# A change to a kernel

A Trainium2 kernel in Tile for eight cores. Each change is traced through the code before it is run; then its result is given, and at the end why.

## The inputs

From the reference program:

~~~python
kernel_name = 'mk_vit_tower_d1_tok_img256_r4_be659f'
~~~

The reference program's inputs, by name, type and shape, before any split over the cores:

~~~text
x: bfloat16 [16, 64, 128, 64]
L0_tok_W: bfloat16 [64, 1152]
L0_attn_Wk: bfloat16 [64, 64]
L0_attn_Wq: bfloat16 [64, 64]
L0_attn_Wv: bfloat16 [64, 64]
L0_attn_Wlr: bfloat16 [64, 1]
L0_attn_blr: bfloat16 [1]
L0_attn_Ws: bfloat16 [2, 64, 64]
L0_attn_bs: bfloat16 [2, 64]
L0_ffn_gate_w: bfloat16 [64, 16]
L0_ffn_gate_b: bfloat16 [16]
L0_ffn_w1: bfloat16 [16, 64, 128]
L0_ffn_w2: bfloat16 [16, 64, 128]
L0_ffn_w3: bfloat16 [16, 128, 64]
~~~

## The kernel

This version passes the check below.

~~~python
import math
import ml_dtypes
import numpy as np
from concourse import mybir
from concourse.kernels.custom_comms.operand import DstId, remote_transfer
from concourse.libnrt import (
    TRN2_NUM_CORES_PER_NODE as NODE,
    PhysicalAddress,
    get_dma_mask_from_physical,
    logical_to_physical_core_id,
)
BF = mybir.dt.bfloat16
F16 = mybir.dt.float16
F32 = mybir.dt.float32
ACT = mybir.ActivationFunctionType
OP = mybir.AluOpType
ENG = mybir.EngineType
LR = 0.001
WD = 0.01
EPS_ADAM = 1e-8
LN_EPS = 1e-5
GSCALE = (2.0 / 64.0) * 0.1 * 0.5
NE = 16
NU = 2 * NE
NSEL = 4
def input_shard_spec():
    return {"x": (("core_a", "core_b", "hbm"), None, None, None)}
def _to_first(node_id_4):
    phys = [logical_to_physical_core_id(lg, node_id_4, trn_type="TRN2") for lg in range(NODE)]
    plan = {}
    for lg, ps in enumerate(phys):
        pd = phys[lg - lg % 8]
        plan[ps] = (lg % 8, pd, get_dma_mask_from_physical(ps, pd), [
            get_dma_mask_from_physical(p, pd) for p in phys[lg - lg % 8 : lg - lg % 8 + 8]
        ])
    return plan
C_ID, C_CEN, C_J, C_DFT, C_TIE, C_END = 0, 128, 256, 384, 400, 416
def _consts():
    c = np.zeros((128, C_END), np.float32)
    c[:, C_ID : C_ID + 128] = np.eye(128)
    blk = np.kron(np.eye(2), np.ones((64, 64))) / 64.0
    c[:, C_CEN : C_CEN + 128] = np.eye(128) - blk
    c[:, C_J : C_J + 128] = blk
    for g in range(2):
        for f in range(9):
            for p in range(16):
                ang = 2.0 * math.pi * f * p / 16.0
                c[64 * g + f, C_DFT + p] = math.cos(ang) / 4.0
                c[64 * g + 9 + f, C_DFT + p] = -math.sin(ang) / 4.0
    c[:, C_TIE : C_TIE + 16] = -np.arange(16) * 2.0**-20
    return c.astype(np.float16)
def _sel():
    c = np.zeros((32, NSEL, 128), np.float32)
    for e in range(NSEL):
        for b in range(2):
            c[16 * b + e, e, 64 * b : 64 * b + 64] = 1.0
    return c.reshape(32, -1).astype(np.float16)
def kernel(tc, ins, outs):
    nc = tc.nc
    out = outs[0]
    x = ins["x"]
    W = ins["L0_tok_W"]
    Ws = ins["L0_attn_Ws"]
    consts_d = nc.inline_tensor(_consts(), name="consts_tab")
    sel_d = nc.inline_tensor(_sel(), name="sel_tab")
    V, S, P, T = nc.vector, nc.scalar, nc.gpsimd, nc.tensor
    H = [slice(0, 512), slice(512, 1024)]
    HALF = [slice(0, 64), slice(64, 128)]
    with (
        tc.sbuf_pool(name="const", bufs=1) as cp,
        tc.sbuf_pool(name="work", bufs=1) as wp,
        tc.sbuf_pool(name="rot", bufs=2) as rp,
        tc.manual_schedule(engines={ENG.PE, ENG.Activation, ENG.DVE, ENG.Pool}),
    ):
        def ct(shape, name, dt=BF):
            return cp.tile(shape, dt, name=name)
        wt = ct([128, 32, 64], "wt")
        cst = ct([128, C_END], "cst", F16)
        S.dma_start(out=cst[:], in_=consts_d[:, :])
        for g in range(2):
            nc.sync.dma_start(
                out=wt[64 * g : 64 * g + 18, :, :],
                in_=W[32 * g : 32 * g + 32, :].rearrange("d (r c) -> r d c", c=64),
            )
        xt = ct([128, 136, 64], "xt")
        xv = x.rearrange("b c t v -> (b c) t v")
        cuts = [0, 40, 72, 104, 128]
        for a, b in zip(cuts[:-1], cuts[1:]):
            nc.sync.dma_start(out=xt[:, a:b, :], in_=xv[:, a:b, :])
        wc = ct([128, 5, 64], "wc")
        wlr = ct([128, 1], "wlr")
        bsc = ct([128, 2], "bsc")
        blr = ct([128, 1], "blr")
        gw = ct([128, 16], "gw")
        gb = ct([128, 16], "gb")
        for b in range(2):
            S.dma_start(out=wc[HALF[b], 0, :], in_=ins["L0_attn_Wk"][:, :])
        S.preload_act_table_set("natural_log_exp_and_others")
        bdw = ct([128, 5, 128], "bdw")
        got = ct([128, 8, 512], "got")
        gotb = [ct([128, 8, 256], f"gotb{b}") for b in range(2)]
        junk = ct([128, 512], "junk")
        V.memset(junk[:].bitcast(mybir.dt.uint32), 0)
        P.memset(bdw[:], 0.0)
        for b in range(2):
            P.dma_start(out=wc[HALF[b], 3:5, :], in_=Ws.rearrange("l d e -> d l e"))
        for b in range(2):
            P.dma_start(out=wlr[HALF[b], :], in_=ins["L0_attn_Wlr"][:, :])
        for b in range(2):
            P.dma_start(out=wc[HALF[b], 2, :], in_=ins["L0_attn_Wv"][:, :])
        for b in range(2):
            P.dma_start(out=wc[HALF[b], 1, :], in_=ins["L0_attn_Wq"][:, :])
        for b in range(2):
            P.dma_start(out=bsc[HALF[b], :], in_=ins["L0_attn_bs"].rearrange("l d -> d l"))
        P.dma_start(
            out=blr[:], in_=ins["L0_attn_blr"].rearrange("(a o) -> a o", a=1).to_broadcast([128, 1])
        )
        for b in range(2):
            P.dma_start(out=gw[HALF[b], :], in_=ins["L0_ffn_gate_w"][:, :])
        P.dma_start(
            out=gb[:],
            in_=ins["L0_ffn_gate_b"].rearrange("(a e) -> a e", a=1).to_broadcast([128, 16]),
        )
        w1t = ct([128, NE, 128], "w1t")
        w2t = ct([128, NE, 128], "w2t")
        w3t = ct([128, NE, 64], "w3t")
        selt = ct([32, NSEL, 128], "selt", F16)
        def late_loads():
            P.dma_start(out=selt[:], in_=sel_d[:, :].rearrange("q (e m) -> q e m", m=128))
            for t, n in ((w1t, "L0_ffn_w1"), (w2t, "L0_ffn_w2")):
                for b in range(2):
                    P.dma_start(out=t[HALF[b], :, :], in_=ins[n].rearrange("e d h -> d e h"))
            P.dma_start(out=w3t[:], in_=ins["L0_ffn_w3"].rearrange("e h o -> h e o"))
        ident = cst[:, C_ID : C_ID + 128]
        cen = cst[:, C_CEN : C_CEN + 128]
        jmat = cst[:, C_J : C_J + 128]
        epsc = ct([128, 1], "epsc", F32)
        V.memset(epsc[:], LN_EPS)
        identb = ct([128, 128], "identb")
        V.tensor_copy(out=identb[:], in_=ident)
        nj = ct([128, 128], "nj")
        V.tensor_scalar_mul(out=nj[:], in0=jmat, scalar1=-1.0)
        i2 = ct([64, 128], "i2")
        V.tensor_copy(out=i2[:, 0:64], in_=ident[0:64, 0:64])
        V.tensor_copy(out=i2[:, 64:128], in_=ident[0:64, 0:64])
        weff = ct([128, 16, 64], "weff", F16)
        WkW1 = ct([128, 128], "WkW1")
        W2T = ct([128, 128], "W2T")
        WkT = ct([128, 128], "WkT")
        h16 = wp.tile([128, 1024], F16, name="h16")
        xn = wp.tile([128, 1024], F16, name="xn")
        q16 = wp.tile([128, 1024], F16, name="q16")
        qlo = wp.tile([128, 1024], F16, name="qlo")
        xq = wp.tile([128, 1024], F16, name="xq")
        s1q = wp.tile([128, 1024], F16, name="s1q")
        s2q = wp.tile([128, 1024], F16, name="s2q")
        hhi = wp.tile([128, 1024], F16, name="hhi")
        hlo = wp.tile([128, 1024], F16, name="hlo")
        xn2 = wp.tile([128, 1024], BF, name="xn2")
        with tc.psum_pool(name="pacc", bufs=1) as pacc:
            acc = [pacc.tile([128, 512], F32, name=f"acc{n}") for n in range(2)]
            with tc.psum_pool(name="pw", bufs=1) as pw:
                wps = [pw.tile([128, 512], F32, name=f"wps{g}") for g in range(2)]
                warm = pw.tile([128, 512], F32, name="warm")
                for _ in range(9):
                    T.matmul(warm[:], lhsT=junk[:, 0:128], rhs=junk[:], start=True, stop=True)
                for g in range(2):
                    for d in range(32):
                        for b in range(2):
                            T.matmul(
                                wps[g][HALF[b], 16 * d : 16 * d + 16],
                                lhsT=wt[64 * g : 64 * g + 18, d, :],
                                rhs=cst[64 * g : 64 * g + 18, C_DFT : C_DFT + 16],
                                start=True,
                                stop=True,
                                tile_position=(64 * g, 64 * b),
                            )
                for _ in range(3):
                    T.matmul(warm[:], lhsT=junk[:, 0:128], rhs=junk[:], start=True, stop=True)
                for g in range(2):
                    src = wps[g][:].rearrange("q (d p) -> q d p", p=16)
                    dst = weff[:, :, 32 * g : 32 * g + 32].rearrange("q p d -> q d p")
                    if g == 0:
                        V.tensor_copy(out=dst, in_=src)
                    else:
                        S.activation(out=dst, in_=src, func=ACT.Copy)
                def stage1(*qs, ps=range(16)):
                    for p in ps:
                        for b in range(2):
                            for q in qs:
                                n, k = divmod(q, 2)
                                o = 1 - b if n == 1 else b
                                t0 = 32 * q + p
                                T.matmul(
                                    acc[n][HALF[o], 256 * k : 256 * k + 256],
                                    lhsT=weff[HALF[b], p, :],
                                    rhs=xt[HALF[b], t0 : t0 + 25 : 8, :],
                                    start=(p == 0 and k == 0),
                                    stop=(p == 15),
                                    tile_position=(64 * b, 64 * o),
                                    skip_group_check=True,
                                )
                stage1(0)
                for b in range(2):
                    P.tensor_copy(out=bdw[HALF[b], :, HALF[b]], in_=wc[HALF[b], :, :])
                Wk, Wq, Wv, W1, W2 = (bdw[:, i, :] for i in range(5))
                wkv = ct([128, 128], "wkv", F16)
                P.tensor_sub(out=wkv[:], in0=Wk, in1=Wv)
                wlr_rep = ct([128, 128], "wlr_rep")
                P.memset(wlr_rep[:], 0.0)
                for b in range(2):
                    P.tensor_copy(
                        out=wlr_rep[HALF[b], HALF[b]], in_=wlr[HALF[b], :].to_broadcast([64, 64])
                    )
                bcol = ct([128, 2], "bcol", F32)
                P.tensor_copy(out=bcol[:], in_=bsc[:])
                hbcol = ct([128, 2], "hbcol", F32)
                P.tensor_scalar_mul(out=hbcol[:], in0=bsc[:], scalar1=0.5)
                hblr = ct([128, 1], "hblr", F32)
                P.tensor_scalar_mul(out=hblr[:], in0=blr[:], scalar1=0.5)
                late_loads()
                nbd = ct([128, 2, 128], "nbd", F16)
                P.memset(nbd[:], 0.0)
                k_tm = wp.tile([128, 8, 2, 65], BF, name="k_tm")
                x1_tm = wp.tile([128, 8, 2, 65], BF, name="x1_tm")
                P.memset(k_tm[:, :, :, 64:65], 1.0)
                P.memset(x1_tm[:, :, :, 64:65], 1.0)
                wdec = ct([128, 2, 65], "wdec", F32)
                P.tensor_scalar_mul(out=wdec[:, :, 0:64], in0=wc[:, 3:5, :], scalar1=1.0 - LR * WD)
                P.tensor_scalar_mul(out=wdec[:, :, 64], in0=bsc[:], scalar1=1.0 - LR * WD)
                bdg = ct([128, 32], "bdg")
                P.memset(bdg[:], 0.0)
                for b in range(2):
                    P.tensor_copy(out=bdg[HALF[b], 16 * b : 16 * b + 16], in_=gw[HALF[b], :])
                for b in range(2):
                    P.memset(gotb[b][:], 0.0)
                gbias = ct([128, 16], "gbias", F32)
                P.tensor_add(out=gbias[:], in0=gb[:], in1=cst[:, C_TIE : C_TIE + 16])
                def spin(t, k):
                    for _ in range(k):
                        T.matmul(t[:], lhsT=junk[:, 0:128], rhs=junk[:], start=True, stop=True)
                def center(n):
                    T.matmul(
                        acc[n][:], lhsT=nj[:], rhs=h16[:, H[n]], start=False, stop=True,
                        skip_group_check=True,
                    )
                    t = rp.tile([128, 512], F16, name="sq")
                    S.activation(out=t[:], in_=acc[n][:], func=ACT.Square)
                    return t
                def rstd(pv):
                    lv = rp.tile([128, 512], F32, name="lv")
                    S.activation(out=lv[:], in_=pv[:], func=ACT.Ln, bias=epsc[:])
                    rs = rp.tile([128, 512], F32, name="rs")
                    S.activation(out=rs[:], in_=lv[:], func=ACT.Exp, scale=-0.5)
                    return rs
                stage1(1, 2)
                V.tensor_copy(
                    out=xt[:, 128:136, :], in_=xt[:, 127:128, :].to_broadcast([128, 8, 64])
                )
                S.activation(out=h16[:, H[0]], in_=acc[0][:], func=ACT.Copy)
                stage1(3, ps=range(8))
                sq0 = center(0)
                stage1(3, ps=range(8, 13))
                pv0 = pw.tile([128, 512], F32, name="pv0")
                T.matmul(pv0[:], lhsT=jmat, rhs=sq0[:], start=True, stop=True)
                rs = rstd(pv0)
                stage1(3, ps=range(13, 16))
                V.tensor_copy(out=h16[:, H[1]], in_=acc[1][:])
                V.tensor_mul(out=xn[:, H[0]], in0=acc[0][:], in1=rs[:])
                tp = pw.tile([128, 2, 128], BF, name="tp", tag="wps1")
                T.transpose(tp[:, 0, :], Wk, identb)
                T.transpose(tp[:, 1, :], W2, identb)
                kk = pw.tile([128, 128], F32, name="kk")
                V.tensor_copy(out=WkT[:], in_=tp[:, 0, :])
                V.tensor_copy(out=W2T[:], in_=tp[:, 1, :])
                warm2 = pw.tile([128, 512], F32, name="warm2", tag="wps0")
                sq1 = center(1)
                spin(warm2, 2)
                T.matmul(kk[:], lhsT=WkT[:], rhs=W1, start=True, stop=True)
                V.tensor_copy(out=WkW1[:], in_=kk[:])
                pv1 = pw.tile([128, 512], F32, name="pv1", tag="pv0")
                T.matmul(pv1[:], lhsT=jmat, rhs=sq1[:], start=True, stop=True)
                spin(warm2, 4)
                rs = rstd(pv1)
                S.preload_act_table_set("silu_and_others")
                V.tensor_mul(out=xn[:, H[1]], in0=acc[1][:], in1=rs[:])
            with tc.psum_pool(name="pp", bufs=6) as pp:
                def mm(name, dt=F32):
                    if dt == BF:
                        return pp.tile([128, 8, 128], BF, name=name, tag="mm")
                    return pp.tile([128, 512], F32, name=name, tag="mm")
                x1 = wp.tile([128, 1024], BF, name="x1")
                gg = wp.tile([128, 1024], BF, name="gg")
                da1 = wp.tile([128, 1024], BF, name="da1")
                da2 = wp.tile([128, 1024], BF, name="da2")
                da1_tm = wp.tile([128, 8, 128], BF, name="da1_tm")
                da2_tm = wp.tile([128, 8, 128], BF, name="da2_tm")
                def two(name):
                    return [rp.tile([128, 512], BF, name=name) for _ in range(2)]
                s1, s2, th, d1, d2 = map(two, ("s1", "s2", "th", "d1", "d2"))
                def f_a1(n):
                    t = mm("a1")
                    T.matmul(t[:], lhsT=WkW1[:], rhs=xn[:, H[n]], start=True, stop=True)
                    return t
                def fwd1(n):
                    a1 = f_a1(n)
                    pk = mm("pk")
                    T.matmul(pk[:], lhsT=Wk, rhs=xn[:, H[n]], start=True, stop=True)
                    S.activation(out=s1[n][:], in_=a1[:], func=ACT.Silu, bias=bcol[:, 0:1])
                    V.tensor_add(out=x1[:, H[n]], in0=pk[:], in1=s1[n][:])
                def alr(n):
                    pl = mm("pl")
                    T.matmul(pl[:], lhsT=wlr_rep[:], rhs=xn[:, H[n]], start=True, stop=True)
                    S.activation(out=th[n][:], in_=pl[:], func=ACT.Tanh, bias=hblr[:], scale=0.5)
                def fwd2(n):
                    a2 = mm("a2")
                    T.matmul(a2[:], lhsT=W2, rhs=x1[:, H[n]], start=True, stop=True)
                    S.activation(out=s2[n][:], in_=a2[:], func=ACT.Silu, bias=bcol[:, 1:2])
                    return a2
                def dsilu(out_, a_, l):
                    S.activation(
                        out=out_[:], in_=a_[:], func=ACT.Derivative_silu, bias=bcol[:, l : l + 1]
                    )
                def ktm(n):
                    kt = mm("kt")
                    for j in range(4):
                        T.matmul(
                            kt[:, 128 * j : 128 * j + 128],
                            lhsT=xn[:, 512 * n + 128 * j : 512 * n + 128 * j + 128],
                            rhs=Wk, start=True, stop=True,
                        )
                    V.tensor_copy(
                        out=k_tm[:, 4 * n : 4 * n + 4, :, 0:64],
                        in_=kt[:].rearrange("q (j b d) -> q j b d", j=4, b=2),
                    )
                def pe_tr(src, n, name):
                    t = mm(name, BF)
                    for j in range(4):
                        T.transpose(
                            t[:, j, :], src[:, 512 * n + 128 * j : 512 * n + 128 * j + 128], identb
                        )
                    return t
                pes = []
                def err_a(n):
                    pe = mm("pe")
                    pes.append(pe)
                    T.matmul(pe[:], lhsT=wkv[:], rhs=xn[:, H[n]], start=True, stop=False)
                    T.matmul(pe[:], lhsT=identb, rhs=s1[n][:], start=False, stop=False)
                def err_b(n):
                    T.matmul(pes[n][:], lhsT=identb, rhs=s2[n][:], start=False, stop=True)
                    V.scalar_tensor_tensor(
                        out=gg[:, H[n]], in0=th[n][:], scalar=1.0, in1=pes[n][:],
                        op0=OP.add, op1=OP.mult,
                    )
                def x1tm(n):
                    t = pe_tr(x1, n, "xtr")
                    V.tensor_copy(
                        out=x1_tm[:, 4 * n : 4 * n + 4, :, 0:64],
                        in_=t[:, 0:4, :].rearrange("q j (b d) -> q j b d", b=2),
                    )
                def back1(n):
                    pd = mm("pd")
                    T.matmul(pd[:], lhsT=identb, rhs=gg[:, H[n]], start=True, stop=False)
                    T.matmul(pd[:], lhsT=W2T[:], rhs=da2[:, H[n]], start=False, stop=True)
                    V.tensor_mul(out=da1[:, H[n]], in0=pd[:], in1=d1[n][:])
                mine = wp.tile([64, 2, 65], BF, name="mine")
                def grad(l, xx, dd):
                    pg = mm("pg")
                    for i in range(16):
                        j, b = divmod(i, 2)
                        T.matmul(
                            pg[0:64, 0:65], lhsT=dd[:, j, HALF[b]], rhs=xx[:, j, b, :],
                            start=(i == 0), stop=(i == 15),
                        )
                    V.tensor_copy(out=mine[:, l, :], in_=pg[0:64, 0:65])
                fwd1(0)
                fwd1(1)
                alr(0)
                err_a(0)
                alr(1)
                a2_0 = fwd2(0)
                ktm(0)
                a2_1 = fwd2(1)
                S.preload_act_table_set("derivative_silu_and_others")
                ktm(1)
                err_a(1)
                err_b(0)
                err_b(1)
                dsilu(d2[0], a2_0, 1)
                dsilu(d2[1], a2_1, 1)
                x1tm(0)
                a1 = f_a1(0)
                dsilu(d1[0], a1, 0)
                V.tensor_mul(out=da2[:, H[0]], in0=gg[:, H[0]], in1=d2[0][:])
                a1 = f_a1(1)
                dsilu(d1[1], a1, 0)
                x1tm(1)
                V.tensor_mul(out=da2[:, H[1]], in0=gg[:, H[1]], in1=d2[1][:])
                def da2tm(n):
                    t = pe_tr(da2, n, "tda")
                    S.activation(
                        out=da2_tm[:, 4 * n : 4 * n + 4, :], in_=t[:, 0:4, :], func=ACT.Copy
                    )
                def da1tm(n):
                    t = pe_tr(da1, n, "tda")
                    V.tensor_copy(out=da1_tm[:, 4 * n : 4 * n + 4, :], in_=t[:, 0:4, :])
                back1(0)
                da2tm(0)
                back1(1)
                da2tm(1)
                da1tm(0)
                da1tm(1)
                grad(1, x1_tm, da2_tm)
                grad(0, k_tm, da1_tm)
                S.preload_act_table_set("silu_and_others")
                every = wp.tile([64, 8, 130], BF, name="every")
                with tc.collective(
                    replica_groups=[list(range(8))], shared_outs=[every[:]], sems=1
                ) as cc:
                    (recv,) = cc.sems
                    inc = cc.remote_dma_broadcast_einops(
                        every[:], mine[:].rearrange("p l c -> p (l c)"), remote_sem=recv,
                        repeat="R p f -> S p R f",
                    )
                    cc.wait_inc(recv, inc, acquire=[every[:]])
                pqs = []
                for n in range(2):
                    pq = mm("pq")
                    pqs.append(pq)
                    T.matmul(pq[:], lhsT=Wq, rhs=xn[:, H[n]], start=True, stop=True)
                    S.activation(out=q16[:, H[n]], in_=pq[:], func=ACT.Copy)
                    V.tensor_sub(out=qlo[:, H[n]], in0=pq[:], in1=q16[:, H[n]])
                def spinm(k):
                    t = mm("warm")
                    spin(t, k)
                spinm(2)
                nb = wp.tile([128, 2], F32, name="nb")
                for l in range(2):
                    pgs = mm("pgs")
                    for r in range(8):
                        for b in range(2):
                            T.matmul(
                                pgs[HALF[b], 0:64],
                                lhsT=every[:, r, 65 * l : 65 * l + 64],
                                rhs=identb[0:64, 0:64],
                                start=(r == 0), stop=(r == 7),
                            )
                    for r in range(8):
                        T.matmul(
                            pgs[:, 64:65], lhsT=i2[:], rhs=every[:, r, 65 * l + 64 : 65 * l + 65],
                            start=(r == 0), stop=(r == 7),
                        )
                    gab = rp.tile([128, 65], F32, name="gab")
                    S.activation(out=gab[:], in_=pgs[:, 0:65], func=ACT.Abs)
                    V.tensor_scalar_add(out=gab[:], in0=gab[:], scalar1=EPS_ADAM / GSCALE)
                    V.reciprocal(out=gab[:], in_=gab[:])
                    gs = rp.tile([128, 65], F32, name="gs")
                    V.tensor_mul(out=gs[:], in0=pgs[:, 0:65], in1=gab[:])
                    for b in range(2):
                        s_ = HALF[b]
                        V.scalar_tensor_tensor(
                            out=nbd[s_, l, s_], in0=gs[s_, 0:64], scalar=-LR,
                            in1=wdec[s_, l, 0:64], op0=OP.mult, op1=OP.add,
                        )
                    V.scalar_tensor_tensor(
                        out=nb[:, l : l + 1], in0=gs[:, 64:65], scalar=-LR,
                        in1=wdec[:, l, 64:65], op0=OP.mult, op1=OP.add,
                    )
                def r1(n):
                    a1 = mm("qa1")
                    T.matmul(a1[:], lhsT=nbd[:, 0, :], rhs=q16[:, H[n]], start=True, stop=True)
                    S.activation(out=s1q[:, H[n]], in_=a1[:], func=ACT.Silu, bias=nb[:, 0:1])
                    V.tensor_add(out=xq[:, H[n]], in0=q16[:, H[n]], in1=s1q[:, H[n]])
                def r2(n):
                    a2 = mm("qa2")
                    T.matmul(a2[:], lhsT=nbd[:, 1, :], rhs=xq[:, H[n]], start=True, stop=True)
                    S.activation(out=s2q[:, H[n]], in_=a2[:], func=ACT.Silu, bias=nb[:, 1:2])
                for t in (q16, qlo):
                    for n in range(2):
                        T.matmul(
                            acc[n][:], lhsT=cen, rhs=t[:, H[n]], start=False, stop=True,
                            skip_group_check=True,
                        )
                r1(0)
                r1(1)
                spinm(2)
                r2(0)
                r2(1)
                for t in (s1q, s2q):
                    for n in range(2):
                        T.matmul(
                            acc[n][:], lhsT=cen, rhs=t[:, H[n]], start=False, stop=True,
                            skip_group_check=True,
                        )
                S.preload_act_table_set("natural_log_exp_and_others")
                sqs = []
                for n in (1, 0):
                    if n == 1:
                        V.tensor_copy(out=hhi[:, H[0]], in_=acc[0][:])
                        V.tensor_sub(out=hlo[:, H[0]], in0=acc[0][:], in1=hhi[:, H[0]])
                    sq2 = rp.tile([128, 512], F16, name="sq")
                    sqs.insert(0, sq2)
                    S.activation(out=sq2[:], in_=acc[n][:], func=ACT.Square)
                V.tensor_copy(out=hhi[:, H[1]], in_=acc[1][:])
            with tc.psum_pool(name="pm", bufs=3) as pm:
                def pair(name):
                    return pm.tile([128, 2, 512], F32, name=name, tag="pair")
                dispb = [cp.tile([128, NE, 512], BF, name=f"dispb{n}") for n in range(2)]
                sls, xss, hids = {}, {}, {}
                def m_sel(e0):
                    db = pair("db")
                    for e in (e0, e0 + 1):
                        T.matmul(
                            db[:, e - e0, :], lhsT=selt[:, e, :], rhs=dT[:, H[0]],
                            start=True, stop=True,
                        )
                    for e in (e0, e0 + 1):
                        xs = rp.tile([128, 512], BF, name="xs", bufs=6)
                        V.tensor_mul(out=xs[:], in0=xn2[:, H[0]], in1=db[:, e - e0, :])
                        xss[e] = xs
                def pieces(u):
                    e = u % NE
                    if u < NU - 4:
                        return [(o, o, e, lambda a: a) for o in range(2)]
                    o, k = divmod(u - (NU - 4), 2)
                    perm = lambda a: a.rearrange("q (jj j v) -> q j jj v", jj=2, j=4)
                    return [(i, o, NE - 4 + 2 * k + i, perm) for i in range(2)]
                def m_h1(u):
                    c, e = divmod(u, NE)
                    t = pair("h1")
                    for i, o, e, perm in pieces(u):
                        T.matmul(
                            t[:, i, :], lhsT=w1t[HALF[o], e, :], rhs=perm(xn2[HALF[o], H[c]]),
                            start=True, stop=True,
                        )
                    sl = rp.tile([128, 2, 512], BF, name="sl", bufs=6)
                    S.activation(out=sl[:], in_=t[:], func=ACT.Silu)
                    sls[u] = sl
                def m_xs(u):
                    c, e = divmod(u, NE)
                    xs = rp.tile([128, 512], BF, name="xs", bufs=6)
                    P.tensor_mul(out=xs[:], in0=xn2[:, H[c]], in1=dispb[c][:, e, :])
                    xss[u] = xs
                def m_h2(u):
                    c, e = divmod(u, NE)
                    t = pair("h2")
                    for i, o, e, perm in pieces(u):
                        T.matmul(
                            t[:, i, :], lhsT=w2t[HALF[o], e, :],
                            rhs=perm(xss[NE * c + e][HALF[o], :]), start=True, stop=True,
                        )
                    hid = rp.tile([128, 2, 512], BF, name="hid", bufs=6)
                    V.tensor_mul(out=hid[:], in0=t[:], in1=sls[u][:])
                    hids[u] = hid
                def m_w3(u):
                    c, e = divmod(u, NE)
                    for b in range(2):
                        T.matmul(
                            y[c][HALF[b], :], lhsT=w3t[:, e, :], rhs=hids[u][:, b, :],
                            start=False, stop=(e == NE - 1), skip_group_check=True,
                        )
                def m_res1(c, i):
                    T.matmul(
                        y[c][:], lhsT=ident, rhs=(h16, q16, s1q, s2q)[i][:, H[c]],
                        start=(i == 0), stop=False, skip_group_check=True,
                    )
                def m_res(c):
                    for i in range(4):
                        m_res1(c, i)
                ov = out.rearrange("(r b) (v h jj j) d -> h jj b v r (j d)", b=2, v=64, h=2, jj=2)
                def fin_a(c):
                    yb = rp.tile([128, 512], F16, name="yb")
                    S.activation(
                        out=yb[:].rearrange("q (j jj v) -> q jj j v", j=4, jj=2),
                        in_=y[c][:].rearrange("q (jj j v) -> q jj j v", jj=2, j=4), func=ACT.Copy,
                    )
                    return yb
                def fin_b(yb):
                    pz = pacc.tile([128, 4, 128], F32, name="pz0", tag="acc0")
                    for j in range(4):
                        T.matmul(
                            pz[:, j, :], lhsT=yb[:, 128 * j : 128 * j + 128], rhs=ident,
                            start=True, stop=True,
                        )
                    return pz
                def fin_c(pz):
                    yt = wp.tile([128, 2, 4, 64], BF, name="yt0")
                    V.tensor_copy(out=yt[:], in_=pz[:].rearrange("q j (b d) -> q b j d", b=2))
                    with tc.collective(
                        replica_groups=[list(range(8))], shared_outs=[got[:]], sems=1
                    ) as cc:
                        (recv,) = cc.sems
                        inc = cc.remote_dma_broadcast_einops(
                            got[:], yt[:].rearrange("q b j d -> q (b j d)"), remote_sem=recv,
                            repeat="R p f -> S p R f",
                        )
                        cc.wait_inc(recv, inc, acquire=[got[:]])
                    for jj in range(2):
                        for b in range(2):
                            nc.sync.dma_start(
                                out=ov[0, jj, b],
                                in_=got[HALF[jj], :, 256 * b : 256 * b + 256],
                            )
                yo, yl = [], []
                def tok_a(yb):
                    for o in range(2):
                        t = pacc.tile([128, 512], F32, name=f"yo{o}", tag=f"acc{o}")
                        yo.append(t)
                        for j in range(4):
                            T.matmul(
                                t[:, 64 * j : 64 * j + 64],
                                lhsT=yb[:, 128 * j : 128 * j + 128], rhs=ident[:, HALF[o]],
                                start=(j == 0), stop=False, skip_group_check=True,
                            )
                def tok_w3(u):
                    for i, o, e, _ in pieces(u):
                        for j in range(4):
                            T.matmul(
                                yo[o][:, 64 * j : 64 * j + 64],
                                lhsT=hids[u][:, i, 128 * j : 128 * j + 128], rhs=w3t[:, e, :],
                                start=False, stop=(e == NE - 1), skip_group_check=True,
                            )
                def tok_y(o):
                    t = wp.tile([128, 256], BF, name=f"yl{o}")
                    yl.append(t)
                    if o == 0:
                        S.activation(out=t[:], in_=yo[o][:, 0:256], func=ACT.Copy)
                    else:
                        V.tensor_copy(out=t[:], in_=yo[o][:, 0:256])
                def send():
                    same = _to_first(0) == _to_first(1)
                    with tc.collective(
                        replica_groups=[list(range(8))], shared_outs=[g[:] for g in gotb], sems=2
                    ) as cc:
                        for arm in tc.SwitchCoreId([ENG.Pool], n=NODE if same else 4 * NODE):
                            rank, pd, mask, masks = _to_first(arm.node_id_4 & 1)[arm.pa.phys]
                            pa = PhysicalAddress.from_phys(pd)
                            for o in range(2):
                                cc.remote_dma_fused([
                                    remote_transfer(
                                        dst_ids=[DstId(rid=pa.rid, pnc=pa.pnc)],
                                        dma_engine_mask=mask, remote_sem=cc.sems[o].sem,
                                        src=yl[o][:], dst=gotb[o][:, rank, :],
                                    )
                                ])
                                if rank == 0:
                                    cc.wait_inc(
                                        cc.sems[o], sum(bin(m).count("1") for m in masks),
                                        acquire=[gotb[o][:]],
                                    )
                    for o in range(2):
                        for jj, q in enumerate((nc.sync, S)):
                            q.dma_start(out=ov[1, jj, 1 - o], in_=gotb[o][HALF[jj], :, :])
                pv = pair("pv")
                lg = pair("lg")
                wrm = pair("wrm")
                def junkmm(t, k):
                    for _ in range(k):
                        T.matmul(t, lhsT=junk[:, 0:128], rhs=junk[:], start=True, stop=True)
                for n in (1, 0):
                    for j in range(4):
                        k = 4 * n + j
                        T.matmul(
                            lg[:, 1, 2 * k : 2 * k + 2],
                            lhsT=sqs[n][:, 128 * j : 128 * j + 128],
                            rhs=cst[:, C_J : C_J + 128 : 64], start=True, stop=True,
                        )
                    T.matmul(pv[:, n, :], lhsT=jmat, rhs=sqs[n][:], start=True, stop=True)
                def g_log(n):
                    for k in range(4 * n, 4 * n + 4):
                        for i, t in enumerate((hhi, hlo)):
                            T.matmul(
                                wrm[:, n, 32 * k : 32 * k + 32],
                                lhsT=t[:, 128 * k : 128 * k + 128],
                                rhs=bdg[:], start=(i == 0), stop=(i == 1),
                            )
                g_log(0)
                def gt(name, k, dt=F32):
                    return [wp.tile([128, 8, k], dt, name=f"{name}{n}") for n in range(2)]
                L, top, msk, disp = gt("L", 16), gt("top", 8), gt("msk", 16, BF), gt("disp", 16, BF)
                z = wp.tile([128, 8, 17], F32, name="z")
                ez = wp.tile([128, 8, 18], BF, name="ez")
                rd = wp.tile([128, 8, 1], F32, name="rd")
                dm, th2, w2nd = (wp.tile([128, 8, 1], F32, name=k) for k in ("dm", "th2", "w2nd"))
                msk1 = wp.tile([128, 8, 16], BF, name="mtop")
                lt = wp.tile([128, 16], F32, name="lt")
                rt = wp.tile([128, 16], F32, name="rt")
                S.activation(out=lt[:], in_=lg[:, 1, 0:16], func=ACT.Ln, bias=epsc[:])
                S.activation(out=rt[:], in_=lt[:], func=ACT.Exp, scale=-0.5)
                lv2 = wp.tile([128, 2, 512], F32, name="lv2")
                rs2 = wp.tile([128, 2, 512], F32, name="rs2")
                S.activation(out=lv2[:], in_=pv[:], func=ACT.Ln, bias=epsc[:])
                S.activation(out=rs2[:], in_=lv2[:], func=ACT.Exp, scale=-0.5)
                bc = lambda t: t.to_broadcast([128, 8, 16])
                def g_evac(n):
                    V.tensor_tensor(
                        out=L[n][:],
                        in0=wrm[:, n, 128 * n : 128 * n + 128].rearrange("q (g e) -> q g e", e=16),
                        in1=bc(rt[:, 8 * n : 8 * n + 8].unsqueeze(2)), op=OP.mult,
                    )
                    V.tensor_tensor(
                        out=L[n][:], in0=L[n][:], in1=bc(gbias[:].unsqueeze(1)), op=OP.add
                    )
                def g_max(n):
                    for g in range(8):
                        V.max(out=top[n][:, g, :], in_=L[n][:, g, :])
                def g_exp0():
                    V.tensor_tensor(
                        out=z[:, :, 0:16], in0=L[0][:], in1=bc(top[0][:, :, 0:1]), op=OP.subtract
                    )
                    V.tensor_sub(out=z[:, :, 16], in0=top[0][:, :, 1], in1=top[0][:, :, 0])
                    S.activation(out=ez[:, :, 0:17], in_=z[:], func=ACT.Exp)
                    V.tensor_tensor(
                        out=msk[0][:], in0=L[0][:], in1=bc(top[0][:, :, 1:2]), op=OP.is_ge
                    )
                def g_disp0():
                    V.tensor_scalar_add(out=rd[:], in0=ez[:, :, 16:17], scalar1=1.0)
                    V.reciprocal(out=rd[:], in_=rd[:])
                    V.tensor_mul(out=msk[0][:], in0=msk[0][:], in1=ez[:, :, 0:16])
                    V.tensor_mul(out=disp[0][:], in0=msk[0][:], in1=bc(rd[:]))
                def g_msk1():
                    V.tensor_sub(out=dm[:], in0=top[1][:, :, 0:1], in1=top[1][:, :, 1:2])
                    V.tensor_tensor(
                        out=msk[1][:], in0=L[1][:], in1=bc(top[1][:, :, 1:2]), op=OP.is_ge
                    )
                    V.tensor_tensor(
                        out=msk1[:], in0=L[1][:], in1=bc(top[1][:, :, 0:1]), op=OP.is_ge
                    )
                def g_tanh1():
                    S.activation(out=th2[:], in_=dm[:], func=ACT.Tanh, scale=0.5)
                def g_disp1():
                    V.tensor_scalar(
                        out=w2nd[:], in0=th2[:], scalar1=-0.5, scalar2=0.5, op0=OP.mult, op1=OP.add
                    )
                    V.tensor_mul(out=msk[1][:], in0=msk[1][:], in1=bc(w2nd[:]))
                    V.tensor_mul(out=msk1[:], in0=msk1[:], in1=bc(th2[:]))
                    V.tensor_add(out=disp[1][:], in0=msk[1][:], in1=msk1[:])
                def pdt_view(t):
                    return t.bitcast(BF).rearrange("q (k t) -> q k t", k=8)
                pdt = [pdt_view(pair("pdt")[:, 0, :]), None]
                dT = wp.tile([32, 1024], BF, name="dT")
                dT_d = nc.dram_tensor("dT_scratch", [32, 1024], BF)
                def g_tr(n):
                    for k in range(4):
                        T.transpose(
                            pdt[n][0:32, k, :],
                            disp[n][:, 2 * k : 2 * k + 2, :].rearrange("q b e -> q (b e)"), identb,
                        )
                def g_dma(n):
                    V.tensor_copy(
                        out=dT[:, H[n]],
                        in_=pdt[n][0:32, 0:4, :].rearrange("q k t -> q (k t)"),
                    )
                    nc.sync.dma_start(out=dT_d[:, H[n]], in_=dT[:, H[n]])
                    cut = [NSEL, 8, 12, 16] if n == 0 else [0, 4, 8, 12, 16]
                    for e0, e1 in zip(cut[:-1], cut[1:]):
                        for b in range(2):
                            nc.sync.dma_start(
                                out=dispb[n][HALF[b], e0:e1, :],
                                in_=dT_d[16 * b + e0 : 16 * b + e1, H[n]]
                                .unsqueeze(0)
                                .to_broadcast([64, e1 - e0, 512]),
                            )
                def g_xn(n):
                    V.tensor_mul(out=xn2[:, H[n]], in0=acc[n][:], in1=rs2[:, n, :])
                g_evac(0)
                g_max(0)
                g_exp0()
                S.preload_act_table_set("silu_and_others")
                V.tensor_sub(out=hlo[:, H[1]], in0=acc[1][:], in1=hhi[:, H[1]])
                g_disp0()
                junkmm(lg[:, 0, :], 7)
                g_log(1)
                junkmm(lg[:, 0, :], 3)
                g_tr(0)
                g_xn(0)
                m_h1(0)
                g_dma(0)
                m_h1(1)
                g_evac(1)
                m_sel(0)
                y = [pacc.tile([128, 512], F32, name="y0", tag="acc0"), None]
                m_res(0)
                def keep_warm(k):
                    for _ in range(k):
                        T.matmul(
                            y[0][:], lhsT=junk[:, 0:128], rhs=junk[:], start=False, stop=False,
                            skip_group_check=True,
                        )
                keep_warm(2)
                g_max(1)
                g_msk1()
                m_h2(0)
                m_h1(2)
                keep_warm(2)
                m_sel(2)
                m_h2(1)
                keep_warm(2)
                for u in range(NU):
                    if NSEL <= u + 4 < NU:
                        m_xs(u + 4)
                    if 3 <= u + 2 < NU:
                        m_h1(u + 2)
                    if u == 1:
                        g_tanh1()
                    if 2 <= u + 1 < NU:
                        m_h2(u + 1)
                    if u == 2:
                        g_xn(1)
                        g_disp1()
                    if u == 4:
                        pdt[1] = pdt_view(
                            pacc.tile([128, 512], F32, name="pdt1", tag="acc1")[:]
                        )
                        g_tr(1)
                    if u == 5:
                        g_dma(1)
                    if u == 7:
                        y[1] = pacc.tile([128, 512], F32, name="y1", tag="acc1")
                    if 7 <= u < 11:
                        m_res1(1, u - 7)
                    if u == NU - 2:
                        tok_a(yb1)
                    if u - 2 >= NU - 4:
                        tok_w3(u - 2)
                    elif u >= 2:
                        m_w3(u - 2)
                    if u - 2 == NU - 5:
                        yb1 = fin_a(1)
                    if u == NE + 1:
                        yb0 = fin_a(0)
                    if u == NE + 2:
                        pz0 = fin_b(yb0)
                    if u == NE + 3:
                        fin_c(pz0)
                tok_y(0)
                tok_w3(NU - 2)
                tok_w3(NU - 1)
                tok_y(1)
                send()
~~~

## The check

Each version is built for the chip and then run in the instruction-level simulator with its race detector on. The run must end, and the outputs must be finite and agree with the reference within bounds. A version can fail by a data race, a semaphore race, a deadlock, NaN or inf, wrong values, a read of memory that it has not written, or a refusal by the build. The simulator fills memory that was never written with NaN and refuses most reads of bytes that still belong to an earlier tile. Tile gives a tile its slot at its first write; tiles of one tag take their slots in the order in which the code first writes them, while other ready work may be reordered; a deadlock over slots is found when the kernel is built.

## Change 1, to the kernel above

~~~diff
--- before.py
+++ after.py
@@ -23,6 +23,7 @@
 NE = 16
 NU = 2 * NE
 NSEL = 4
+NTOK = NU - 5
 def input_shard_spec():
     return {"x": (("core_a", "core_b", "hbm"), None, None, None)}
 def _to_first(node_id_4):
@@ -515,16 +516,23 @@
                             start=True, stop=True,
                         )
                     for e in (e0, e0 + 1):
-                        xs = rp.tile([128, 512], BF, name="xs", bufs=6)
+                        xs = rp.tile([128, 512], BF, name="xs", bufs=8)
                         V.tensor_mul(out=xs[:], in0=xn2[:, H[0]], in1=db[:, e - e0, :])
                         xss[e] = xs
                 def pieces(u):
-                    e = u % NE
-                    if u < NU - 4:
-                        return [(o, o, e, lambda a: a) for o in range(2)]
-                    o, k = divmod(u - (NU - 4), 2)
-                    perm = lambda a: a.rearrange("q (jj j v) -> q j jj v", jj=2, j=4)
-                    return [(i, o, NE - 4 + 2 * k + i, perm) for i in range(2)]
+                    c, v = divmod(u, NE)
+                    if c == 0:
+                        pe = [(0, v), (1, v)]
+                    elif v == 0:
+                        pe = [(0, 0), (0, 1)]
+                    elif v == NE - 1:
+                        pe = [(1, NE - 2), (1, NE - 1)]
+                    else:
+                        pe = [(0, v + 1), (1, v - 1)]
+                    perm = lambda a: a
+                    if u >= NTOK:
+                        perm = lambda a: a.rearrange("q (jj j v) -> q j jj v", jj=2, j=4)
+                    return [(i, o, e, perm) for i, (o, e) in enumerate(pe)]
                 def m_h1(u):
                     c, e = divmod(u, NE)
                     t = pair("h1")
@@ -538,7 +546,7 @@
                     sls[u] = sl
                 def m_xs(u):
                     c, e = divmod(u, NE)
-                    xs = rp.tile([128, 512], BF, name="xs", bufs=6)
+                    xs = rp.tile([128, 512], BF, name="xs", bufs=8)
                     P.tensor_mul(out=xs[:], in0=xn2[:, H[c]], in1=dispb[c][:, e, :])
                     xss[u] = xs
                 def m_h2(u):
@@ -553,10 +561,10 @@
                     V.tensor_mul(out=hid[:], in0=t[:], in1=sls[u][:])
                     hids[u] = hid
                 def m_w3(u):
-                    c, e = divmod(u, NE)
-                    for b in range(2):
-                        T.matmul(
-                            y[c][HALF[b], :], lhsT=w3t[:, e, :], rhs=hids[u][:, b, :],
+                    c = u // NE
+                    for i, o, e, _ in pieces(u):
+                        T.matmul(
+                            y[c][HALF[o], :], lhsT=w3t[:, e, :], rhs=hids[u][:, i, :],
                             start=False, stop=(e == NE - 1), skip_group_check=True,
                         )
                 def m_res1(c, i):
@@ -771,6 +779,7 @@
                 g_disp0()
                 junkmm(lg[:, 0, :], 7)
                 g_log(1)
+                m_xs(NSEL)
                 junkmm(lg[:, 0, :], 3)
                 g_tr(0)
                 g_xn(0)
@@ -797,8 +806,8 @@
                 m_h2(1)
                 keep_warm(2)
                 for u in range(NU):
-                    if NSEL <= u + 4 < NU:
-                        m_xs(u + 4)
+                    if NSEL <= u + 5 < NU:
+                        m_xs(u + 5)
                     if 3 <= u + 2 < NU:
                         m_h1(u + 2)
                     if u == 1:
@@ -819,13 +828,13 @@
                         y[1] = pacc.tile([128, 512], F32, name="y1", tag="acc1")
                     if 7 <= u < 11:
                         m_res1(1, u - 7)
-                    if u == NU - 2:
+                    if u == NTOK + 2:
                         tok_a(yb1)
-                    if u - 2 >= NU - 4:
+                    if u - 2 >= NTOK:
                         tok_w3(u - 2)
                     elif u >= 2:
                         m_w3(u - 2)
-                    if u - 2 == NU - 5:
+                    if u - 2 == NTOK - 1:
                         yb1 = fin_a(1)
                     if u == NE + 1:
                         yb0 = fin_a(0)
@@ -833,8 +842,8 @@
                         pz0 = fin_b(yb0)
                     if u == NE + 3:
                         fin_c(pz0)
+                tok_w3(NU - 2)
                 tok_y(0)
-                tok_w3(NU - 2)
                 tok_w3(NU - 1)
                 tok_y(1)
                 send()
~~~

### Trace

1. The hunks in order.
- `NTOK = NU - 5`, so 27: a constant only.
- `m_sel`: the `xs` tag of pool `rot` goes from 6 to 8 slots.
- `pieces(u)`: for c = 1 it pairs experts and halves differently; the permuted view starts at unit 27 instead of 28.
- `m_xs`: the same tag with 8 slots.
- `m_w3`: loops over `pieces(u)`, writing `y[c][HALF[o], :]` from `hids[u][:, i, :]`.
- New call `m_xs(NSEL)` after `g_log(1)`: GpSimd reads `xn2` and `dispb[0]` and writes an `xs` tile.
- Loop: `m_xs(u + 5)` replaces `m_xs(u + 4)`.
- `tok_a`, `tok_w3` and `fin_a(1)` move one unit earlier (`acc0`, `acc1`, `yb`).
- Tail: `tok_w3(NU - 2)` moves ahead of `tok_y(0)`.

2. Space. The `xs` slots are [128, 512] bf16, 1024 bytes per partition, so two more add 2 KiB. The large residents are `dispb` 32768, `xt` 17408, `got` and `gotb` 16384 together, ten `wp` halves 20480, `sl` and `hid` 12288 each and `xs` 8192. With the remaining tiles the sum is about 180 KiB, against the roughly 208 KiB the Trainium skill gives in "SBUF — State Buffer". It is not near the limit.

3. Does `pieces` cover each (half, expert) once for c = 1? Unit v = 0 gives (0,0), (0,1). Units 1 to 14 give (0, v+1), so half 0 gets 2 to 15, and (1, v-1), so half 1 gets 0 to 13. Unit 15 gives (1,14), (1,15). Both halves have 0 to 15 exactly once. For c = 0 it is the old pairing. Closed by the branch ranges.

4. Are the `xs` tiles made in time for the new pairing? Unit 16+v reads `xss[16 + v + 1]` and `xss[16 + v - 1]`. In trip u, `m_h2(u + 1)` needs at most `xss[u + 2]`, while `m_xs(u + 5)` has been written in code order. Unit 16 needs 16 and 17; at trip 15, `m_xs(20)` has already been called. The last trip calling `m_xs` is u = 26, with index 31. Unit 31 needs 30 and 31. No key is missing.

5. Do 8 slots lock? The write order of the tag becomes 4, 0, 1, 2, 3, 5, 6, and so on. Trip u = 0 writes index 5, trip 2 writes index 7 as the eighth tile, and trip 3 writes index 8, which needs the slot of a tile already read. Index 4 is read by `m_h2(4)`, called in trip 3 after `m_xs(8)`. PE can reach `m_h2(4)`: that instruction needs `xss[4]` and the `sl`/`h1` work, none of which needs index 8. In trip 4 index 9 needs one too; indices 0 and 1 are long since read, by `m_h2(0)` and `m_h2(1)` before the loop. A middle trip, u = 20, writes index 25, which takes index 17's slot; index 17 is last read by unit 18, issued in trip 17. No cycle.

6. `m_w3` with two pieces of one half. Unit 16 accumulates experts 0 and 1 onto `y[1][HALF[0]]`, with `hids[16][:, 0]` and `[:, 1]`, matching the order in which `m_h1` and `m_h2` filled `t[:, i, :]`. `start=False` follows `m_res1(1, 0)` with `start=True`, which runs at u = 7. PE order keeps the accumulation. Closed.

7. The token-major tail. At u = 28, `m_w3(26)` runs, then `u - 2 == NTOK - 1` gives `yb1 = fin_a(1)`. At u = 29 = NTOK + 2, `tok_a(yb1)` starts `yo`, then `tok_w3(27)`. Trips 30 and 31 add units 28 and 29, and the tail adds 30 and 31. Units 27 to 31 use the permuted view for both `w1` and `w2` operands, matching `fin_a`'s token permutation, so the columns agree. `yo0` reuses `acc0` after `pz0` was read in `fin_c` at u = 19; `yo1` reuses `acc1` after `fin_a(1)` reads `y[1]`. Unit 30 is (0,15), (1,13), the last contribution to half 0, so `tok_y(0)` after `tok_w3(NU - 2)` sees all of it; unit 31 touches only half 1. Closed.

8. The new early call. `m_xs(NSEL)` is `m_xs(4)`: c, e = 0, 4, and it issues
`P.tensor_mul(out=xs[:], in0=xn2[:, H[0]], in1=dispb[c][:, e, :])`.
Operands are SBUF only, legal for GpSimd. Who writes `xn2[:, H[0]]` first? The only writer is `g_xn`: `V.tensor_mul(out=xn2[:, H[n]], ...)`. The printed order is now `g_log(1)`, `m_xs(NSEL)`, `junkmm(lg[:, 0, :], 3)`, `g_tr(0)`, `g_xn(0)`. The read precedes `g_xn(0)` in code order.

9. Is the other operand written earlier? `dispb[0][:, 4, :]` is filled only in `g_dma(0)`, by the DMAs with `cut = [NSEL, 8, 12, 16]`, whose first piece covers experts 4 to 7. `g_dma(0)` comes after `g_xn(0)` and `m_h1(0)`. It also depends on `dT`, filled from `pdt` after `g_tr(0)`, likewise after the new call. Neither operand has a writer before the read.

10. Could the dependency tracking still make the read wait for those writes? Tile derives dependencies from the access history in the order the code emits instructions, so a read emitted ahead of the write makes a write-after-read edge: `g_xn(0)` and the DMAs wait for the GpSimd read. GpSimd is also among the `manual_schedule` engines. Nothing turns the later write into a producer. In the earlier code `m_xs(4)` was called at u = 0, after both `g_xn(0)` and `g_dma(0)`; the move crosses both.

11. Does any earlier code write these tiles, such as a memset? `xn2` is only declared with the `wp` tiles, and `dispb` only by `cp.tile` at the `pm` block. The memsets cover `junk`, `bdw`, `wlr_rep`, `nbd`, the ones columns, `bdg`, `gotb` and `epsc`. Both operands are tiles with no first write yet, hence no initialised bytes.

12. Weighing. The rearranged pairing, slot counts and tail all close. The moved read in step 8 is certain on every schedule: expert 4 of the first half multiplies unwritten `xn2` by unwritten `dispb[0]`, before any value could reach `m_h2(4)` or an output. It is met as a read of tiles never written; NaN in the output would be only a later consequence. A refusal while building, since the tile lacks a slot at that read, is the lesser alternative.

Verdict before the run: it reads memory that it has not written, or goes out of bounds (chance of passing: 2 in 100).

### Result

The version read memory that it had not written, or went out of bounds.

~~~text
concourse.bass_interp.WorkerFailure: Worker process crashed during simulation: 2 (exit code 1), 7 (exit code 1)
Worker 2 raised RuntimeError: Attempt to read data for sbuf tensor xn2_171 (id: 41) accessed memory that's uninitialized
(The other workers' errors are in this exception's `raised`, and on stderr.)
~~~

## Trying a fix

Steps 8 to 10 found it: worker 2's uninitialized `xn2_171` (id 41) is the `xn2` read by `m_xs(NSEL)`, ahead of `g_xn(0)`. The repair must put the call after `g_xn(0)` and `g_dma(0)`; after `m_sel(2)`, the `xs` tiles also come in numerical order.

~~~diff
--- before.py
+++ after.py
@@ -780,5 +780,4 @@
                 junkmm(lg[:, 0, :], 7)
                 g_log(1)
-                m_xs(NSEL)
                 junkmm(lg[:, 0, :], 3)
                 g_tr(0)
@@ -804,4 +803,5 @@
                 keep_warm(2)
                 m_sel(2)
+                m_xs(NSEL)
                 m_h2(1)
                 keep_warm(2)
~~~

Both operands of unit 4's product now have their writers earlier in the code. The `xs` order becomes 0 to 31: with eight slots, trip u writes index u + 5 over index u - 3, whose last reader is at most unit u - 2, issued in trip u - 3. No space is added. The remaining risk is a fault in the new pairing or the earlier tail that the crash hid; their coverage, tile reuse and permuted views recount correctly. Chance of passing: 90 in 100.

The patched version passed the check.

The run confirms the moved call and the `xs` reuse that the forecast recounts; the new pairing and the earlier tail pass with it (simulator only, not run on a chip). The patch cures the fault, since both operands now have producers. It gives up only the call's place ahead of `g_tr(0)`, where neither operand existed. Directly after `g_dma(0)` is another place, with index 4 first in `xs`; no run tested that.

## Why change 1 failed

Tile builds dependencies from the order in which the code emits accesses, so a write emitted later becomes a successor of the read, not its producer. Before the change, `m_xs(4)` was called in the loop's first trip, behind both writers.

A chip would be harmed (not run): expert 4's product for the first half would use whatever SBUF held, and `m_h2(4)` and then `m_w3(4)` carry it into `y[0]`.

The trace in hindsight. Steps 8 to 11 decided it, and the message confirms them on `xn2`; `dispb[0]`, equally unwritten there, is not named by it. Steps 3, 4, 6 and 7 recount correctly. Step 2 is false in its total: the tiles it lists come to about 117 KiB, and with all the remaining tiles of the three SBUF pools the sum is about 198 KiB, not 180. That leaves only about 10 KiB below the roughly 208 KiB, so "It is not near the limit" is false too, though the tiles do fit. The patched version settles the doubts on space, pairing and the earlier token-major tail for the simulator. It writes the `xs` tiles in numerical order, so the order that step 5 follows, with index 4 first, was not put to the test by its run.

To carry over. When a software-pipelined producer is moved a step earlier by adding a prologue call, check that every operand of that call has its writer above the new place in code order, since Tile orders a read only after writes already emitted.
